# A change to a kernel

A Trainium2 kernel in raw Bass. Each change is traced through the code before it is run; then its result is given, and at the end why.

## The kernel

This version passes the check below. Parts that the changes do not touch are left out, as marked.

~~~python
from contextlib import ExitStack
import concourse.bass as bass
from concourse import mybir
F32 = mybir.dt.float32
F32R = mybir.dt.float32r
BF16 = mybir.dt.bfloat16
U32 = mybir.dt.uint32
ALU = mybir.AluOpType
ACT = mybir.ActivationFunctionType
AX_X = mybir.AxisListType.X
P = 128
UNROLL = 4
FEATURE_EPS = 1e-6
DEN_EPS = 1e-6
LN_EPS = 1e-5
MASKED = -1e30
WINDOW = 64
HALVES = 4
ACT_JOBS = ([("s1", a, 1) for a in range(4)] + [("kx2", 0, 1), ("qx2", 0, 2)] + [("s2t", a, 3) for a in range(4)]
            + [("qx", 0, 0), ("kx", 0, 0), ("pv1", 0, 1), ("pv2", 0, 3), ("qm", 0, 2)])
DVE_JOBS = [("xT", 0, 0), ("x2T", 0, 4), ("qkv", 0, 0), ("lg", 0, 4), ("rk", 0, 4), ("y1", 0, 1),
            ("y2", 0, 3), ("y1T", 0, 1), ("y2T", 0, 3), ("o1", 0, 1), ("o2", 0, 3)]
class Step:
    def __init__(self, n, i=None, batches=32):
        self.n, self.i, self.batches = n, i, batches
    def has(self, lag):
        return 0 <= self.n - lag < self.batches
    def lin(self, value, per_step):
        return value if self.i is None else self.i * (per_step * UNROLL) + value
    def batch(self, lag):
        return self.lin(self.n - lag, 1)
    def slot(self, lag, ring):
        return (self.n - lag) % ring
    def upto(self, lag, per_batch=1, back=0, extra=0):
        if self.n - lag - back < 0:
            return None
        return self.lin((self.n - lag - back + 1) * per_batch + extra, per_batch)
    def landed(self, lag, per_batch, ring, back=0):
        if self.n - lag - back < 0:
            return None
        return self.lin(per_batch * ((self.n - lag - back) // ring + 1), per_batch // ring)
    def job(self, jobs, name, u, lag, back=0):
        at = [k for k, j in enumerate(jobs) if j[0] == name and j[1] == u][0]
        step = self.n - lag - back + jobs[at][2]
        if self.n - lag - back < 0:
            return None
        return self.lin(step * len(jobs) + at + 1, len(jobs))
class Seq:
    def __init__(self, eng, sem, per_step, behind):
        self.eng, self.sem, self.n, self.per_step, self.i, self.behind = eng, sem, 0, per_step, None, behind
    def mark(self, ins):
        self.n += 1
        ins.then_inc(self.sem, 1)
        return self.n
    def wait(self, mark=None, alone=False):
        n = self.n if mark is None else mark
        n = n if self.i is None else self.i * (self.per_step * UNROLL) + n
        wait(self.eng, self.sem, n, self.behind if alone else None)
def wait(eng, sem, value, behind=None):
    if sem is None or value is None or (isinstance(value, int) and value <= 0):
        return
    eng.wait_ge(sem, value)
    if behind is not None and not isinstance(value, int):
        eng.sem_inc(behind, 1)
def decoder(nc, x, ctx_in, qkv_w, qkv_b, out_w, out_b, proj_w, proj_b, wg, W1, b1, W2, b2, out):
    B, T, D = x.shape
    E, _, F = W1.shape
    HD = 8
    H = D // HD
    G = P // (HALVES * HD)
    NA = H // G
# ... lines 72 to 74 left out
    N = B * T
    CAP = int(N / E * 1.25) + 1
    ER = 112
    ET = -(-CAP // ER)
    CAPP = ER * ET
    HALF = -(-CAP // 2)
    USED = 2 * HALF
    TRASH = E * CAPP
    FC = F // P
    LAST = 4
    LOOP = (2 * UNROLL, B)
    SCALE = float(HD) ** -0.5
    BIG = 1e6
# ... lines 88 to 95 stand in the diff
            return ctx.enter_context(nc.sbuf_tensor(name, shape, dt))
        def ring(name, n, shape, dt=F32):
            return [sb(f"{name}{k}", shape, dt) for k in range(n)]
        def sem(name):
            return ctx.enter_context(nc.semaphore(name))
        act_bank = [ctx.enter_context(nc.psum_tensor(f"act_bank{k}", [P, 512], F32)) for k in range(4)]
        max_bank = [ctx.enter_context(nc.psum_tensor(f"max_bank{k}", [P, 512], F32)) for k in range(2)]
        dve_bank = [ctx.enter_context(nc.psum_tensor(f"dve_bank{k}", [P, 512], F32)) for k in range(2)]
        ident = sb("ident", [P, P])
        identb = sb("identb", [P, P], BF16)
# ... lines 106 to 112 stand in the diff
        wqkvT = sb("wqkvT", [P, 3 * D])
        woT = sb("woT", [P, D])
        wpT = sb("wpT", [P, D])
        wg_sb = sb("wg_sb", [P, E])
        b1_rows = sb("b1_rows", [E * FC, P])
# ... lines 118 to 121 left out
        b2b = sb("b2b", [P, E, D])
# ... lines 123 to 139 left out
        A1, P2 = scores[0:2], scores[2:4]
# ... lines 141 to 163 left out
        r2 = sb("r2", [P, D])
        st2 = sb("st2", [P, 6])
# ... lines 166 to 174 stand in the diff
        lexp = sb("lexp", [P, E])
        esum = ring("esum", 2, [P, 1])
        cand = sb("cand", [P, E])
        top = ring("top", 2, [P, 1])
        oh = ring("oh", 2, [P, E], BF16)
# ... lines 180 to 185 left out
        over = sb("over", [P, 1])
        slot2 = sb("slot2", [P, 1])
# ... lines 188 to 198 stand in the diff
            return [arena[0:rows, at + k * d0 * d1:at + (k + 1) * d0 * d1].rearrange("p (a b) -> p a b", a=d0)
# ... lines 200 to 215 stand in the diff
        consts = sem("consts")
        setup_full = sem("setup_full")
        setup_done = sem("setup_done")
        act_full = sem("act_full")
        act_done = sem("act_done")
        max_full = sem("max_full")
# ... lines 222 to 228 stand in the diff
        v2_ready = sem("v2_ready")
        spread_zero = sem("spread_zero")
# ... lines 231 to 237 left out
        x1_ready = sem("x1_ready")
        x1b_ready = sem("x1b_ready")
# ... lines 240 to 246 stand in the diff
        slot_ready = sem("slot_ready")
        scattered = [sem(f"scattered{k}") for k in range(4)]
# ... lines 249 to 251 left out
        eb_in = [sem(f"eb_in{k}") for k in range(3)]
        t_full = sem("t_full")
        t_done = sem("t_done")
        h_full = sem("h_full")
# ... lines 256 to 273 stand in the diff
            return act_bank[(s.n * len(ACT_JOBS) + at) % 4]
        def dve_slot(s, name):
            at = [k for k, j in enumerate(DVE_JOBS) if j[0] == name][0]
# ... lines 277 to 312 stand in the diff
            sp.dma_start(w_rows[:, 4, :], proj_w).then_inc(weights_in, 16)
            sp.dma_start(wg_sb[:], wg).then_inc(weights_in, 16)
# ... lines 315 to 318 left out
            sp.dma_start(b2b[:], b2.unsqueeze(0).broadcast_to([P, E, D])).then_inc(weights_in, 16)
            for k in range(1, 4):
# ... lines 321 to 330 stand in the diff
                    sp.dma_start(copy[part, j].bitcast(F32), src[part].bitcast(F32)).then_inc(landing, 16)
            def step(s):
                if s.has(1):
                    k = s.slot(1, 2)
                    wait(sp, act_done, s.job(ACT_JOBS, "kx2", 0, 1), passed)
                    wait(sp, max_full, s.upto(1, NA, 2), passed)
                    spread(s, KE2[k], KT2[s.slot(1, 4)], ke_in[k], 3 * HD)
                if s.n >= 1 and (s.i is not None or s.n + 3 < B):
                    k = s.slot(-3, 4)
                    wait(sp, dve_full, s.job(DVE_JOBS, "xT", 0, 1), passed)
                    wait(sp, xb_ready, s.upto(1), passed)
                    wait(sp, kx2_ready, s.upto(1), passed)
                    wait(sp, v2_ready, s.upto(1), passed)
                    if s.i is None:
                        load_batch(s.n + 3, k)
                    else:
                        b = s.batch(-3)
                        sp.dma_start(X[k][:], x[bass.ds(b, 1)].rearrange("o t d -> (o t) d")).then_inc(x_in[k], 16)
                        sp.dma_start(C[k][:], ctx_in[bass.ds(b, 1)].rearrange("o t d -> (o t) d")).then_inc(x_in[k], 16)
                if s.has(0):
                    k = s.slot(0, 2)
                    wait(sp, act_done, s.job(ACT_JOBS, "qx", 0, 0), passed)
                    wait(sp, act_full, s.job(ACT_JOBS, "s1", NA - 1, 0, 2), passed)
                    spread(s, QE[k], QT[k], qe_in[k], VW)
                if s.has(2):
                    k = s.slot(2, 2)
# ... lines 357 to 364 stand in the diff
            def expert_rows(e):
                sp.dma_start(EB[e % 3][:], buf[e * CAPP:(e + 1) * CAPP, :].rearrange("(c p) d -> p c d", p=ER)).then_inc(
                    eb_in[e % 3], 16)
            expert_weights(0)
            expert_weights(1)
            for k in range(4):
                sp.wait_ge(scattered[k], 16 * (B // 4))
# ... lines 372 to 393 stand in the diff
            g.memset(zeros[:], 0.0).then_inc(consts, 1)
            g.memset(ident[:], 0.0).then_inc(consts, 1)
            g.memset(identb[:], 0.0).then_inc(consts, 1)
# ... lines 397 to 404 stand in the diff
            g.affine_select(out=upto_t[:], in_=upto_t[:], compare_op=ALU.is_ge, fill=0.0, base=0,
# ... lines 406 to 412 stand in the diff
                last = g.memset(rank_w[:, e:e + 1], float(E - e))
            last.then_inc(consts, 1)
            for k in range(2):
                g.memset(V1[k][:], 0.0)
                g.memset(QX2[k][:].bitcast(F32), 0.0)
                g.memset(KX2[k][:].bitcast(F32), -1.0)
# ... lines 419 to 426 stand in the diff
            pool.wait_ge(consts, CONSTS)
            pool.wait_ge(weights_in, 16 * 9)
            own = Seq(pool, pool_own, 2, passed)
# ... lines 430 to 433 left out
            def step(s):
                if s.has(2):
# ... lines 436 to 447 stand in the diff
                    wait(pool, var1_ready, s.upto(0, 1, 2), passed)
                    g.tensor_tensor(xb[s.slot(0, 2)][:], X[k][:], outb[:], ALU.add).then_inc(xb_ready, 1)
                if s.has(0):
                    kx, c = KX2[s.slot(0, 2)], heads(C[s.slot(0, 4)][:])
                    wait(pool, act_full, s.job(ACT_JOBS, "kx2", 0, 0, 2), passed)
                    own.mark(g.tensor_copy(kx[:, :, 0:3:2, :], twice(c)))
                    own.wait()
                    g.tensor_tensor(kx[:, :, 1, :], c, kx[:, :, 0, :].bitcast(F32), ALU.subtract).then_inc(kx2_ready, 1)
                if s.has(2):
                    qx = QX2[s.slot(2, 2)][:, :, 3, :]
                    m = mx[s.slot(2, 2)][:].unsqueeze(2)
                    wait(pool, max_done, s.upto(2, NA), passed)
                    wait(pool, act_full, s.job(ACT_JOBS, "qx2", 0, 2), passed)
                    own.mark(g.tensor_copy(qx[:, :, 0:1], m))
                    own.wait()
                    g.tensor_tensor(qx[:, :, 1:2], m, qx[:, :, 0:1].bitcast(F32), ALU.subtract).then_inc(qm_ready, 1)
                if s.has(4):
                    k = s.slot(4, 4)
# ... lines 466 to 472 stand in the diff
                if s.has(1):
                    wait(pool, var1_ready, s.upto(1), passed)
                    g.tensor_tensor(rs1[:], ve1[:], minus_half[:, 0:1], ALU.pow).then_inc(rstd1_ready, 1)
# ... lines 476 to 513 stand in the diff
            pe.wait_ge(weights_in, 16 * 9)
            for k in range(4):
                pe.transpose(max_bank[0][:, k * P:(k + 1) * P], w_rows[:, k, :], ident[:])
            pe.transpose(max_bank[1][:, 0:P], w_rows[:, 4, :], ident[:])
            pe.transpose(max_bank[1][:, P:P + E * FC], b1_rows[:], ident[0:E * FC, 0:E * FC]).then_inc(setup_full, 1)
            pe.wait_ge(setup_done, 1)
            def act_take(s, name, u=0):
                at = [k for k, j in enumerate(ACT_JOBS) if j[0] == name and j[1] == u][0]
# ... lines 522 to 525 left out
            def dve_take(s, name):
                at = [k for k, j in enumerate(DVE_JOBS) if j[0] == name][0]
# ... lines 528 to 531 left out
            def transposed(s, name, src, lag, ready, value):
# ... lines 533 to 537 left out
                for a in range(NA):
                    mm = pe.transpose(bank[:, a * P:(a + 1) * P],
# ... lines 540 to 546 left out
            def weighted(s, name, lag, scores, V):
                if not s.has(lag):
                    pe.drain().then_inc(act_full, 1)
# ... lines 550 to 559 stand in the diff
                mm.then_inc(act_full, 1)
            def maxima(s, groups):
                if not s.has(2):
# ... lines 563 to 573 left out
            def turned(s, name, lag, src, product):
# ... lines 575 to 578 left out
                for a in range(NA):
                    mm = pe.transpose(bank[:, a * P:(a + 1) * P], src[:, a, :], ident[:])
                mm.then_inc(dve_full, 1)
            def step(s):
                bank = small(s, "xT", 0)
                if bank is not None:
                    k = s.slot(0, 4)
                    wait(pe, x_in[k], s.landed(0, LOADED, 4))
                    pe.transpose(bank[:, 0:P], X[k][:], ident[:]).then_inc(dve_full, 1)
                for a in range(NA):
                    if not s.has(1):
# ... lines 590 to 606 stand in the diff
                    pe.matmul(bank[:, 0:3 * D], xT[s.slot(0, 2)][:], wqkvT[:], start=True, stop=True).then_inc(dve_full, 1)
                bank = small(s, "lg", 4)
                if bank is not None:
                    wait(pe, dve_done, s.job(DVE_JOBS, "x2T", 0, 4))
                    pe.matmul(bank[:, 0:E], x2T[s.slot(4, 2)][:], wg_sb[:], start=True, stop=True).then_inc(dve_full, 1)
# ... lines 612 to 639 left out
                for name, lag, product, y in (("y1T", 1, "y1", y1), ("y2T", 3, "y2", y2)):
                    bank = small(s, name, lag)
                    if bank is not None:
                        wait(pe, dve_done, s.job(DVE_JOBS, product, 0, lag))
                        pe.transpose(bank[:, 0:P], y[s.slot(lag, 2)][:].rearrange("p h d -> p (h d)"),
                                     ident[:]).then_inc(dve_full, 1)
                for name, lag, product, yT, w in (("o1", 1, "y1T", y1T, woT), ("o2", 3, "y2T", y2T, wpT)):
                    bank = small(s, name, lag)
# ... lines 648 to 654 stand in the diff
            pe.wait_ge(max_done, B * G)
            TB = [(0, 4), (4, ET)]
            def turn_rows(e):
                pe.wait_ge(eb_in[e % 3], 16 * (e // 3 + 1))
                for n, (c0, c1) in enumerate(TB):
# ... lines 660 to 666 stand in the diff
                pe.wait_ge(t_done, 2 * e + 2)
                pe.wait_ge(w_in[e % 2], 32 * (e // 2 + 1))
                rows = ebT[e % 2][:].rearrange("p c r -> p (c r)")
# ... lines 670 to 676 left out
            def second_layer(e):
                pe.wait_ge(h_done, 2 * FC * (e + 1))
                for c in range(ET):
                    n, rows = e * ET + c, tile_rows(c)
                    if n >= 2:
                        pe.wait_ge(y_done, n - 1)
                    for f in range(FC):
                        mm = pe.matmul(max_bank[n % 2][0:rows, 0:D], hT[e % 2][:, f, c * ER:c * ER + rows],
# ... lines 685 to 693 left out
        def _(act):
# ... lines 695 to 702 left out
            def step(s):
                for a in range(NA):
                    if not s.has(1):
                        act.drain().then_inc(act_done, 1)
                        continue
# ... lines 708 to 715 stand in the diff
                move(s, "qx2", 2, QT2[s.slot(2, 2)], (max_full, s.upto(2, NA, 2)))
                for a in range(NA):
                    if not s.has(3):
                        act.drain().then_inc(act_done, 1)
# ... lines 720 to 728 left out
                if s.has(4):
                    k = s.slot(4, 2)
                    wait(act, logits_ready, s.upto(4))
                    wait(act, slot_ready, s.upto(4, 1, 2))
# ... lines 733 to 741 stand in the diff
                    nc.scalar.copy(V2[s.slot(1, 4)][:, :, 0:HD],
                                   C[s.slot(1, 4)][:].rearrange("p (h d) -> p h d", d=HD)).then_inc(v2_ready, 1)
                move(s, "pv1", 1, yx1, (dve_full, s.job(DVE_JOBS, "y1", 0, 1, 1)))
# ... lines 745 to 751 stand in the diff
                        j = 2 * FC * e + 2 * f + half
                        act.wait_ge(h_full, j + 1)
                        if j % (2 * FC) == 0 and e >= 2:
                            act.wait_ge(y_full, (e - 1) * ET)
# ... lines 756 to 761 stand in the diff
            dve.wait_ge(weights_in, 16 * 9)
            dve.wait_ge(setup_full, 1)
            dve.wait_ge(consts, CONSTS)
            v.tensor_copy(wqkvT[:], max_bank[0][:, 0:3 * D])
# ... lines 766 to 770 left out
            for tile in QE + KE2 + QME:
                last = v.memset(tile[:].bitcast(F32), 0.0)
# ... lines 773 to 803 left out
            def residuals(s):
                parts = [("o1", 1, r1, st1, mv1, ve1, xb[s.slot(1, 2)], xb_ready, var1_ready),
                         ("o2", 3, r2, st2, mv2, ve2, x1b[s.slot(3, 4)], x1b_ready, var2_ready)]
                for name, lag, r, _, _, _, base, ready, _ in parts:
# ... lines 808 to 811 left out
                    wait(dve, ready, s.upto(lag))
                    v.tensor_tensor(r[:], dve_slot(s, name)[:, 0:D], base[:], ALU.add).then_inc(dve_done, 1)
                parts = [part for part in parts if s.has(part[1])]
                marks = []
# ... lines 816 to 823 stand in the diff
                    v.tensor_scalar(ve[:], mv[:, 1:2], LN_EPS, None, ALU.add).then_inc(ready, 1)
            def step(s):
                moved(s, "xT", 0, xT[s.slot(0, 2)])
                if s.has(2):
# ... lines 828 to 834 left out
                    own.mark(v.tensor_copy(qx[:, :, 0:2, :], xx.unsqueeze(2).broadcast_to([P, H, 2, HD])))
                    own.wait()
                    v.tensor_tensor(qx[:, :, 2, :], xx, qx[:, :, 0, :].bitcast(F32), ALU.subtract).then_inc(qx2_ready, 1)
# ... lines 838 to 849 stand in the diff
                    wait(dve, dve_full, s.job(DVE_JOBS, "qkv", 0, 0))
                    own.mark(v.tensor_tensor(qkz[:], bank[:, 0:2 * D], qkvb[:, 0:2 * D], ALU.add))
                    wait(dve, act_full, s.job(ACT_JOBS, "pv1", 0, 0, 2))
# ... lines 853 to 862 left out
                    for stack, high, low, z in ((QX, slice(0, 2), slice(2, 4), qk[:, 0:D]),
                                                (KX, slice(0, 4, 2), slice(1, 4, 2), qk[:, D:2 * D])):
                        last = v.tensor_tensor(stack[s.slot(0, 2)][:, :, low, :], twice(z),
# ... lines 866 to 894 left out
                if s.has(4):
# ... lines 896 to 905 left out
                    own.mark(v.tensor_scalar(over[:], rank[:], float(CAP), BIG, ALU.is_gt, ALU.mult))
                    own.mark(v.tensor_tensor(slot1[:], slot0[:], rank[:], ALU.add))
                    own.mark(v.tensor_scalar(valid[:], rank[:], float(CAP), None, ALU.is_le))
                    wait(dve, esum_ready, s.upto(4))
# ... lines 910 to 921 stand in the diff
                normed(s)
# ... lines 923 to 929 stand in the diff
                    if n == 0 and e >= 2:
# ... lines 931 to 969 stand in the diff
    import numpy as _np
# ... lines 971 to 984 left out
~~~

## The check

Each version is built for the chip and then run in the instruction-level simulator with its race detector on. The run must end, and the outputs must be finite and agree with the reference within bounds. A version can fail by a data race, a semaphore race, a deadlock, NaN or inf, wrong values, a read of memory that it has not written, or a refusal by the build. The simulator fills memory that was never written with NaN and refuses most reads of bytes that still belong to an earlier tile.

## Change 1, to the kernel above

~~~diff
--- before.py
+++ after.py
@@ -88,8 +88,8 @@
     assert T == P and D == P and USED <= CAPP and B % UNROLL == 0
     def tile_rows(c):
         return min(ER, USED - c * ER)
-    buf = nc.dram_tensor("expert_in", [TRASH, D], F32, kind="Internal").ap()
-    ybuf = nc.dram_tensor("expert_out", [TRASH + 1, D], F32, kind="Internal").ap()
+    GATE, TOKEN, DR = D, D + 1, D + 2
+    buf = nc.dram_tensor("expert_in", [TRASH, DR], F32, kind="Internal").ap()
     ctx = ExitStack()
     with ctx:
         def sb(name, shape, dt=F32):
@@ -106,7 +106,8 @@
         upto_t = sb("upto_t", [P, P], BF16)
         onesb = sb("onesb", [P, P], BF16)
         window = sb("window", [P, NA, P], BF16)
-        zeros = sb("zeros", [P, TRASH // 8])
+        later = sb("later", [P, G, P], BF16)
+        zeros = sb("zeros", [P, TRASH * DR // P // 10])
         minus_half = sb("minus_half", [P, 4])
         rank_w = sb("rank_w", [P, E])
         w_rows = sb("w_rows", [P, 5, D])
@@ -166,9 +167,12 @@
         mv2 = sb("mv2", [P, 2])
         ve2 = sb("ve2", [P, 1])
         rs2 = sb("rs2", [P, 1])
-        x2 = ring("x2", 4, [P, D])
+        x2 = ring("x2", 4, [P, DR])
+        fbv = sb("fbv", [P, 1])
+        fbe = sb("fbe", [P, 1])
+        fbs = ring("fbs", 2, [P, 1])
+        fb = ring("fb", 2, [P, D])
         x2T = ring("x2T", 2, [P, P])
-        x2_all = sb("x2_all", [P, B, D])
         lg = ring("lg", 2, [P, E])
         lmax = sb("lmax", [P, 1])
         nlmax = ring("nlmax", 2, [P, 1])
@@ -188,11 +192,9 @@
         valid = sb("valid", [P, 1])
         rsum = sb("rsum", [P, 1])
         sidx = ring("sidx", 4, [P, 1], U32)
-        gidx_all = sb("gidx_all", [P, B], U32)
-        gate_all = sb("gate_all", [P, B])
         w1_sb = ring("w1_sb", 2, [P, F])
         w2_sb = ring("w2_sb", 2, [P, FC, D])
-        EB = ring("EB", 3, [ER, ET, D])
+        EB = ring("EB", 3, [ER, ET, DR])
         def late(at, rows, d0, d1):
             end = at + 2 * d0 * d1
             assert end <= 4 * SC
@@ -200,16 +202,19 @@
                     for k in range(2)], end
         ebT, end = late(0, P, ET, ER)
         hT, end = late(end, P, FC, USED)
-        yE, end = late(end, ER, ET, D)
-        GR = 4
-        gi = ring("gi", 8, [P, 1], U32)
-        gy, end = late(0, P, GR, D)
-        r3, end = late(end, P, GR, D)
-        st3 = sb("st3", [P, GR, 6])
-        mv3 = ring("mv3", 2, [P, GR, 2])
-        ve3 = ring("ve3", 2, [P, GR])
-        rs3 = ring("rs3", 2, [P, GR])
-        ot, end = late(end, P, GR, D)
+        xg, end = late(end, ER, ET, D)
+        GT = 2
+        GROUPS = E * ET // GT
+        PER = ET // GT
+        r3 = ring("r3", 2, [ER, ET, D])
+        ot = ring("ot", 4, [ER, GT, D])
+        unfilled = sb("unfilled", [ER, ET])
+        idx = ring("idx", 3, [ER, ET], U32)
+        st3 = sb("st3", [ER, GT, 6])
+        mv3 = ring("mv3", 2, [ER, ET, 2])
+        ve3 = ring("ve3", 2, [ER, ET])
+        rs3 = ring("rs3", 2, [ER, ET])
+        nm3 = ring("nm3", 2, [ER, ET])
         weights_in = sem("weights_in")
         zeros_out = sem("zeros_out")
         x_in = [sem(f"x_in{k}") for k in range(4)]
@@ -222,7 +227,6 @@
         max_done = sem("max_done")
         dve_full = sem("dve_full")
         dve_done = sem("dve_done")
-        causal = sem("causal")
         xb_ready = sem("xb_ready")
         qkx_ready = sem("qkx_ready")
         kx2_ready = sem("kx2_ready")
@@ -240,7 +244,9 @@
         var2_ready = sem("var2_ready")
         rstd2_ready = sem("rstd2_ready")
         x2_ready = sem("x2_ready")
-        x2_kept = sem("x2_kept")
+        fbs_ready = sem("fbs_ready")
+        fb_ready = sem("fb_ready")
+        fb_out = [sem(f"fb_out{k}") for k in range(2)]
         logits_ready = sem("logits_ready")
         esum_ready = sem("esum_ready")
         oh_ready = sem("oh_ready")
@@ -256,18 +262,14 @@
         h_done = sem("h_done")
         y_full = sem("y_full")
         y_done = sem("y_done")
-        ye_out = [sem(f"ye_out{k}") for k in range(2)]
         passed = sem("passed")
-        gi_ready = sem("gi_ready")
-        gathered = [sem(f"gathered{k}") for k in range(2)]
+        idx_ready = sem("idx_ready")
         var3_ready = sem("var3_ready")
         rstd3_ready = sem("rstd3_ready")
         ot_ready = sem("ot_ready")
         comb_own = sem("comb_own")
-        out_done = [sem(f"out_done{k}") for k in range(2)]
-        CONSTS = 15
-        COMB = 3 * GR
-        NW = 14
+        out_done = [sem(f"out_done{k}") for k in range(4)]
+        CONSTS = 17
         block = ctx.enter_context(nc.Block())
         def act_slot(s, name, u, lag):
             at = [k for k, j in enumerate(ACT_JOBS) if j[0] == name and j[1] == u][0]
@@ -277,36 +279,14 @@
             return dve_bank[(s.n * len(DVE_JOBS) + at) % 2]
         def lag_of(jobs, name):
             return [j[2] for j in jobs if j[0] == name][0]
-        def run(eng, step, loop_end=LOOP[1]):
-            for n in range(LOOP[0]):
-                step(Step(n))
-            with eng.Fori(0, (loop_end - LOOP[0]) // UNROLL) as i:
-                for k in range(UNROLL):
-                    step(Step(LOOP[0] + k, i))
-            for n in range(loop_end, B + LAST):
-                step(Step(n))
-        def run_own(eng, own, step):
-            for n in range(LOOP[0]):
-                step(Step(n))
-            start = own.n
-            with eng.Fori(0, (LOOP[1] - LOOP[0]) // UNROLL) as i:
-                own.i = i
-                for k in range(UNROLL):
-                    step(Step(LOOP[0] + k, i))
-            assert own.n - start == own.per_step * UNROLL, (own.n - start, own.per_step)
-            own.i = None
-            own.n = start + own.per_step * (LOOP[1] - LOOP[0])
-            for n in range(LOOP[1], B + LAST):
-                step(Step(n))
+        def run(step):
+            for n in range(B + LAST):
+                step(Step(n, None, B))
         @block.sync
         def _(sp):
             def load_batch(b, k):
                 sp.dma_start(X[k][:], x[b]).then_inc(x_in[k], 16)
                 sp.dma_start(C[k][:], ctx_in[b]).then_inc(x_in[k], 16)
-            for count in (gi_ready, var3_ready):
-                sp.sem_inc(count, 1)
-            for k in range(2):
-                sp.sem_inc(out_done[k], 16)
             sp.dma_start(w_rows[:, 0:3, :], qkv_w.rearrange("(k p) d -> p k d", p=P)).then_inc(weights_in, 16)
             load_batch(0, 0)
             sp.dma_start(w_rows[:, 3, :], out_w).then_inc(weights_in, 16)
@@ -321,10 +301,9 @@
                 load_batch(k, k)
             sp.wait_ge(consts, 1)
             zview = buf.rearrange("n d -> (n d)").rearrange("(p f) -> p f", p=P)
-            part = TRASH // 8
-            for k in range(8):
+            part = TRASH * DR // P // 10
+            for k in range(10):
                 sp.dma_start(zview[:, k * part:(k + 1) * part], zeros[:]).then_inc(zeros_out, 16)
-            sp.dma_start(ybuf[TRASH:TRASH + 1, :], zeros[0:1, 0:D]).then_inc(zeros_out, 16)
             def spread(s, copy, src, landing, rows):
                 for j in range(G):
                     part = slice(VW * j, VW * j + rows)
@@ -357,8 +336,12 @@
                     wait(sp, act_done, s.job(ACT_JOBS, "qm", 0, 2), passed)
                     wait(sp, act_full, s.job(ACT_JOBS, "s2t", NA - 1, 2, 2), passed)
                     spread(s, QME[k], QM2[k], qme_in[k], VW)
+                if s.has(4):
+                    b = s.batch(4)
+                    wait(sp, fb_ready, b + 1)
+                    sp.dma_start(out[b], fb[b % 2][:]).then_inc(fb_out[b % 2], 16)
             sp.wait_ge(spread_zero, 1)
-            run(sp, step, B - UNROLL)
+            run(step)
             def expert_weights(e):
                 sp.dma_start(w1_sb[e % 2][:], W1[e]).then_inc(w_in[e % 2], 16)
                 sp.dma_start(w2_sb[e % 2][:], W2[e].rearrange("(c p) d -> p c d", p=P)).then_inc(w_in[e % 2], 16)
@@ -372,22 +355,15 @@
             for e in range(3):
                 expert_rows(e)
             for e in range(E):
-                if e + 3 < E:
-                    sp.wait_ge(t_full, 2 * e + 2)
-                    expert_rows(e + 3)
                 if e + 2 < E:
                     sp.wait_ge(y_full, (e + 1) * ET)
                     expert_weights(e + 2)
-                sp.wait_ge(y_done, (e + 1) * ET)
-                sp.dma_start(ybuf[e * CAPP:(e + 1) * CAPP, :].rearrange("(c p) d -> p c d", p=ER),
-                             yE[e % 2][:]).then_inc(ye_out[e % 2], 16)
-            with sp.Fori(0, B // GR // 2) as i:
-                for k in range(2):
-                    wait(sp, ot_ready, i * (2 * GR) + (k + 1) * GR, passed)
-                    dst = out[bass.ds(i * (2 * GR) + k * GR, GR)]
-                    sp.dma_start(dst.rearrange("b t d -> t b d"), ot[k][:]).then_inc(out_done[k], 16)
-            for k in range(2):
-                sp.wait_ge(out_done[k], 16 * (B // GR // 2) + 16)
+                if e + 3 < E:
+                    sp.wait_ge(y_done, (e + 1) * ET)
+                    sp.wait_ge(idx_ready, e + 1)
+                    expert_rows(e + 3)
+            for k in range(4):
+                sp.wait_ge(out_done[k], 16 * GT * (GROUPS // 4))
         @block.gpsimd
         def _(pool):
             g = nc.gpsimd
@@ -397,8 +373,9 @@
             g.memset(upto_t[:], 1.0).then_inc(consts, 1)
             g.memset(onesb[:], 1.0).then_inc(consts, 1)
             g.memset(window[:], 0.0).then_inc(consts, 1)
+            g.memset(later[:], 0.0).then_inc(consts, 1)
             g.memset(minus_half[:], -0.5).then_inc(consts, 1)
-            pool.wait_ge(consts, 7)
+            pool.wait_ge(consts, 8)
             diag = dict(pattern=[[-1, P]], channel_multiplier=1, base=0)
             g.affine_select(out=ident[:], in_=ident[:], compare_op=ALU.not_equal, fill=1.0, **diag).then_inc(consts, 1)
             g.affine_select(out=identb[:], in_=identb[:], compare_op=ALU.not_equal, fill=1.0, **diag).then_inc(consts, 1)
@@ -406,7 +383,9 @@
                             pattern=[[1, P]], channel_multiplier=-1).then_inc(consts, 1)
             g.affine_select(out=window[:], in_=window[:], compare_op=ALU.is_ge, fill=MASKED, base=WINDOW,
                             pattern=[[0, NA], [1, P]], channel_multiplier=-1).then_inc(consts, 1)
-            pool.wait_ge(consts, 11)
+            g.affine_select(out=later[:], in_=later[:], compare_op=ALU.is_ge, fill=MASKED, base=0,
+                            pattern=[[0, G], [1, P]], channel_multiplier=-1).then_inc(consts, 1)
+            pool.wait_ge(consts, 13)
             g.affine_select(out=window[:], in_=window[:], compare_op=ALU.is_ge, fill=MASKED, base=WINDOW,
                             pattern=[[0, NA], [-1, P]], channel_multiplier=1).then_inc(consts, 1)
             for e in range(E):
@@ -419,8 +398,10 @@
                 g.memset(carry[k][:], 0.0)
             for k in range(4):
                 last = g.memset(V2[k][:], 0.0)
+                g.iota(x2[k][:, TOKEN:TOKEN + 1], pattern=[[0, 1]], base=1 + k * P, channel_multiplier=1,
+                       allow_small_or_imprecise_dtypes=True)
             last.then_inc(consts, 1)
-            pool.wait_ge(consts, 14)
+            pool.wait_ge(consts, 16)
             for tile in V1 + V2:
                 last = g.memset(tile[:, :, HD:HD + 1], 1.0)
             last.then_inc(consts, 1)
@@ -436,12 +417,6 @@
                     wait(pool, x1_ready, s.upto(2), passed)
                     wait(pool, var2_ready, s.upto(2, 1, 4), passed)
                     g.tensor_tensor(x1b[s.slot(2, 4)][:], x1[s.slot(2, 2)][:], projb[:], ALU.add).then_inc(x1b_ready, 1)
-                if s.has(1):
-                    for a in range(NA):
-                        wait(pool, act_done, s.job(ACT_JOBS, "s1", a, 1), passed)
-                        sc = A1[s.slot(1, 2)][:, a]
-                        g.affine_select(out=sc, in_=sc, compare_op=ALU.is_ge, fill=0.0, base=0,
-                                        pattern=[[0, G], [1, P]], channel_multiplier=-1).then_inc(causal, 1)
                 if s.has(0):
                     k = s.slot(0, 4)
                     wait(pool, x_in[k], s.landed(0, LOADED, 4), passed)
@@ -466,7 +441,7 @@
                     wait(pool, x2_ready, s.upto(4), passed)
                     wait(pool, slot_ready, s.upto(4), passed)
                     if s.n == 4:
-                        pool.wait_ge(zeros_out, 16 * 9)
+                        pool.wait_ge(zeros_out, 16 * 10)
                     g.indirect_dma_start(out=buf, out_offset=bass.IndirectOffsetOnAxis(ap=sidx[k][:], axis=0),
                                          in_=x2[k][:], in_offset=None, bounds_check=TRASH - 1,
                                          oob_is_err=False).then_inc(scattered[k], 16)
@@ -476,38 +451,44 @@
                 if s.has(3):
                     wait(pool, var2_ready, s.upto(3), passed)
                     g.tensor_tensor(rs2[:], ve2[:], minus_half[:, 0:1], ALU.pow).then_inc(rstd2_ready, 1)
-            run_own(pool, own, step)
-            pool.wait_ge(zeros_out, 16 * 9)
+                    wait(pool, rstd2_ready, s.upto(3))
+                    own.mark(g.tensor_scalar(fbv[:], mv2[:, 1:2], rs2[:], rs2[:], ALU.mult, ALU.mult))
+                    own.wait()
+                    own.mark(g.tensor_scalar(fbe[:], fbv[:], LN_EPS, None, ALU.add))
+                    own.wait()
+                    wait(pool, fb_ready, s.upto(3, 1, 2))
+                    g.tensor_tensor(fbs[s.slot(3, 2)][:], fbe[:], minus_half[:, 0:1], ALU.pow).then_inc(fbs_ready, 1)
+            run(step)
+            def root(n):
+                e, c = n // PER, n % PER * GT
+                pool.wait_ge(var3_ready, n + 1)
+                if e >= 2:
+                    pool.wait_ge(ot_ready, (e - 1) * ET)
+                own.mark(g.tensor_tensor(rs3[e % 2][:, c:c + GT], ve3[e % 2][:, c:c + GT], minus_half[0:ER, 0:GT], ALU.pow))
+                own.wait()
+                for t in range(c, c + GT):
+                    last = g.tensor_scalar(nm3[e % 2][:, t:t + 1], mv3[e % 2][:, t, 0:1], rs3[e % 2][:, t:t + 1], -1.0,
+                                           ALU.mult, ALU.mult)
+                last.then_inc(rstd3_ready, 1)
+            def scatter(n):
+                e = n // PER
+                pool.wait_ge(idx_ready, e + 1)
+                for t in range(GT):
+                    c = n * GT % ET + t
+                    rows = tile_rows(c)
+                    pool.wait_ge(ot_ready, n * GT + t + 1)
+                    g.indirect_dma_start(out=out.rearrange("b t d -> (b t) d"),
+                                         out_offset=bass.IndirectOffsetOnAxis(ap=idx[e % 3][0:rows, c:c + 1], axis=0),
+                                         in_=ot[n % 4][0:rows, t, :], in_offset=None, bounds_check=N - 1,
+                                         oob_is_err=False).then_inc(out_done[n % 4], 16)
             for k in range(2):
-                pool.wait_ge(ye_out[k], 16 * (E // 2))
-            pool.wait_ge(slot_ready, B)
-            def at(i, per_pass, first):
-                return first if i is None else i * per_pass + first
-            def gather(n, i=None):
-                k = n % 2
-                if n > 0:
-                    wait(pool, var3_ready, at(i, 2, n), passed)
-                for c in range(GR):
-                    g.tensor_copy(gi[k * GR + c][:],
-                                  gidx_all[:, bass.ds(at(i, 2 * GR, n * GR + c), 1)]).then_inc(gi_ready, 1)
-                for c in range(GR):
-                    wait(pool, gi_ready, at(i, 2 * GR, n * GR + c + 2), passed)
-                    g.indirect_dma_start(out=gy[k][:, c, :], out_offset=None, in_=ybuf,
-                                         in_offset=bass.IndirectOffsetOnAxis(ap=gi[k * GR + c][:], axis=0),
-                                         bounds_check=TRASH, oob_is_err=False).then_inc(gathered[k], 16)
-            def root(n, i=None):
-                k = n % 2
-                wait(pool, var3_ready, at(i, 2, n + 2), passed)
-                g.tensor_tensor(rs3[k][:], ve3[k][:], minus_half[:, 0:GR], ALU.pow).then_inc(rstd3_ready, 1)
-            GROUPS = B // GR
-            gather(0)
-            with pool.Fori(0, GROUPS // 2 - 1) as i:
-                for n in range(2):
-                    gather(n + 1, i)
-                    root(n, i)
-            gather(GROUPS - 1)
-            root(GROUPS - 2)
-            root(GROUPS - 1)
+                pool.wait_ge(fb_out[k], 16 * (B // 2))
+            for n in range(GROUPS):
+                root(n)
+                if n >= PER:
+                    scatter(n - PER)
+            for n in range(GROUPS - PER, GROUPS):
+                scatter(n)
         @block.tensor
         def _(pe):
             pe.wait_ge(consts, CONSTS)
@@ -550,10 +531,7 @@
                     return
                 bank = act_take(s, name)
                 for a in range(NA):
-                    if name == "pv1":
-                        wait(pe, causal, s.upto(lag, NA, 0, a + 1 - NA))
-                    else:
-                        wait(pe, act_done, s.job(ACT_JOBS, "s2t", a, lag))
+                    wait(pe, act_done, s.job(ACT_JOBS, "s1" if name == "pv1" else "s2t", a, lag))
                     for j in range(G):
                         mm = pe.matmul(bank[VW * j:VW * (j + 1), a * P:(a + 1) * P], V[:, a * G + j, :],
                                        scores[:, a, j, :], start=True, stop=True, tile_position=(0, VW * j))
@@ -590,17 +568,18 @@
                         pe.drain().then_inc(act_full, 1)
                         continue
                     bank = act_take(s, "s1", a)
+                    pe.matmul(bank[:], identb[:], later[:].rearrange("p j c -> p (j c)"), start=True, stop=False)
                     if a == 0:
                         wait(pe, act_done, s.job(ACT_JOBS, "kx", 0, 1))
                         wait(pe, qe_in[s.slot(1, 2)], s.landed(1, SPREAD, 2))
                     pe.matmul(bank[:], KT[s.slot(1, 2)][:, a, :], QE[s.slot(1, 2)][:, :, a, :],
-                              start=True, stop=True).then_inc(act_full, 1)
+                              start=False, stop=True).then_inc(act_full, 1)
                 transposed(s, "kx2", KX2[s.slot(1, 2)], 1, kx2_ready, s.upto(1))
                 transposed(s, "qx2", QX2[s.slot(2, 2)], 2, qx2_ready, s.upto(2))
                 bank = small(s, "x2T", 4)
                 if bank is not None:
                     wait(pe, x2_ready, s.upto(4))
-                    pe.transpose(bank[:, 0:P], x2[s.slot(4, 4)][:], ident[:]).then_inc(dve_full, 1)
+                    pe.transpose(bank[:, 0:P], x2[s.slot(4, 4)][:, 0:D], ident[:]).then_inc(dve_full, 1)
                 bank = small(s, "qkv", 0)
                 if bank is not None:
                     wait(pe, dve_done, s.job(DVE_JOBS, "xT", 0, 0))
@@ -648,7 +627,7 @@
                     if bank is not None:
                         wait(pe, dve_done, s.job(DVE_JOBS, product, 0, lag))
                         pe.matmul(bank[:, 0:D], yT[s.slot(lag, 2)][:], w[:], start=True, stop=True).then_inc(dve_full, 1)
-            run(pe, step)
+            run(step)
             STEPS = B + LAST
             pe.wait_ge(act_done, STEPS * len(ACT_JOBS))
             pe.wait_ge(dve_done, STEPS * len(DVE_JOBS))
@@ -660,7 +639,7 @@
                     if e > 0:
                         pe.wait_ge(t_done, 2 * e - 1 + n)
                     for c in range(c0, c1):
-                        mm = pe.transpose(dve_bank[n][:, (c - c0) * ER:(c - c0 + 1) * ER], EB[e % 3][:, c, :],
+                        mm = pe.transpose(dve_bank[n][:, (c - c0) * ER:(c - c0 + 1) * ER], EB[e % 3][:, c, 0:D],
                                           ident[0:ER, 0:ER])
                     mm.then_inc(t_full, 1)
             def first_layer(e):
@@ -708,8 +687,8 @@
                     wait(act, act_full, s.job(ACT_JOBS, "s1", a, 1))
                     if a == 0:
                         wait(act, act_full, s.job(ACT_JOBS, "pv1", 0, 1, 2))
-                    nc.scalar.copy(A1[s.slot(1, 2)][:, a].rearrange("p j t -> p (j t)"),
-                                   act_slot(s, "s1", a, 1)[:]).then_inc(act_done, 1)
+                    nc.scalar.activation(A1[s.slot(1, 2)][:, a].rearrange("p j t -> p (j t)"),
+                                         act_slot(s, "s1", a, 1)[:], ACT.Relu).then_inc(act_done, 1)
                 k = s.slot(1, 2)
                 move(s, "kx2", 1, KT2[s.slot(1, 4)], (act_full, s.job(ACT_JOBS, "s2t", NA - 1, 1, 4)),
                      (ke_in[k], s.landed(1, SPREAD, 2, 4)))
@@ -733,9 +712,12 @@
                     nc.scalar.activation(lexp[:], lg[k][:], ACT.Exp, bias=nlmax[k][:],
                                          accum_out=esum[k][:]).then_inc(esum_ready, 1)
                 if s.has(4):
-                    wait(act, x2_ready, s.upto(4), passed)
-                    nc.scalar.copy(x2_all[:, bass.ds(s.batch(4), 1), :].rearrange("p o d -> p (o d)"),
-                                   x2[s.slot(4, 4)][:]).then_inc(x2_kept, 1)
+                    b = s.batch(4)
+                    wait(act, x2_ready, b + 1)
+                    wait(act, fbs_ready, b + 1)
+                    wait(act, fb_out[b % 2], 16 * (b // 2))
+                    nc.scalar.activation(fb[b % 2][:], x2[b % 4][:, 0:D], ACT.Copy, scale=fbs[b % 2][:]).then_inc(
+                        fb_ready, 1)
                 if s.has(1):
                     wait(act, x_in[s.slot(1, 4)], s.landed(1, LOADED, 4))
                     wait(act, act_full, s.job(ACT_JOBS, "pv2", 0, 1, 4))
@@ -745,7 +727,18 @@
                 move(s, "pv2", 3, yx2, (dve_full, s.job(DVE_JOBS, "y2", 0, 3, 1)))
                 k = s.slot(2, 2)
                 move(s, "qm", 2, QM2[k], (qme_in[k], s.landed(2, SPREAD, 2, 2)))
-            run(act, step)
+            run(step)
+            def scaled(n):
+                e = n // PER
+                act.wait_ge(rstd3_ready, n + 1)
+                if n >= 4:
+                    act.wait_ge(out_done[n % 4], 16 * GT * (n // 4))
+                for t in range(GT):
+                    c = n * GT % ET + t
+                    rows = tile_rows(c)
+                    nc.scalar.activation(ot[n % 4][0:rows, t, :], r3[e % 2][0:rows, c, :], ACT.Identity,
+                                         bias=nm3[e % 2][0:rows, c:c + 1],
+                                         scale=rs3[e % 2][0:rows, c:c + 1]).then_inc(ot_ready, 1)
             for e in range(E):
                 for f in range(FC):
                     for half in range(2):
@@ -756,6 +749,11 @@
                         nc.scalar.activation(hT[e % 2][:, f, half * HALF:(half + 1) * HALF],
                                              act_bank[j % 4][:, 0:HALF], ACT.Gelu,
                                              bias=b1T[:, e * FC + f:e * FC + f + 1]).then_inc(h_done, 1)
+                if e > 0:
+                    for n in range((e - 1) * PER, e * PER):
+                        scaled(n)
+            for n in range((E - 1) * PER, E * PER):
+                scaled(n)
         @block.vector
         def _(dve):
             v = nc.vector
@@ -816,8 +814,10 @@
                 for name, lag, r, st, *_ in parts:
                     wait(dve, dve_done, s.job(DVE_JOBS, name, 0, lag))
                     marks.append(own.mark(v.bn_stats(st[:], r[:])))
-                for k, (_, _, _, st, mv, *_) in enumerate(parts):
+                for k, (name, _, _, st, mv, *_) in enumerate(parts):
                     own.wait(marks[k], alone=True)
+                    if name == "o2":
+                        wait(dve, fbs_ready, s.upto(3, 1, 1))
                     marks[k] = own.mark(v.bn_aggr(mv[:], st[:]))
                 for k, (_, _, _, _, mv, ve, _, _, ready) in enumerate(parts):
                     own.wait(marks[k])
@@ -838,12 +838,15 @@
                 if s.has(4):
                     wait(dve, rstd2_ready, s.upto(4))
                     wait(dve, dve_full, s.job(DVE_JOBS, "x2T", 0, 4, 4))
-                    wait(dve, x2_kept, s.upto(4, 1, 4))
+                    wait(dve, fb_ready, s.upto(4, 1, 4))
                     if s.upto(4, 1, 4) is not None:
                         q = (s.n - 4) // 4
                         wait(dve, scattered[s.slot(4, 4)], 16 * q if s.i is None else s.i * 16 + 16 * q)
-                    v.tensor_scalar(x2[s.slot(4, 4)][:], r2[:], mv2[:, 0:1], rs2[:], ALU.subtract,
+                    v.tensor_scalar(x2[s.slot(4, 4)][:, 0:D], r2[:], mv2[:, 0:1], rs2[:], ALU.subtract,
                                     ALU.mult).then_inc(x2_ready, 1)
+                    if s.n - 4 >= 4:
+                        token = x2[s.slot(4, 4)][:, TOKEN:TOKEN + 1]
+                        v.tensor_scalar(token, token, float(4 * P), None, ALU.add)
                 moved(s, "x2T", 4, x2T[s.slot(4, 2)])
                 if s.has(0):
                     bank = dve_slot(s, "qkv")
@@ -910,12 +913,11 @@
                     own.mark(v.reciprocal(rsum[:], esum[k][:]))
                     own.wait()
                     own.mark(v.tensor_tensor(slot2[:], slot1[:], over[:], ALU.add))
-                    v.tensor_tensor(gate_all[:, bass.ds(b, 1)], rsum[:], valid[:], ALU.mult)
+                    own.mark(v.tensor_tensor(x2[s.slot(4, 4)][:, GATE:GATE + 1], rsum[:], valid[:], ALU.mult))
                     own.wait()
                     if s.upto(4, 1, 4) is not None:
                         q = (s.n - 4) // 4
                         wait(dve, scattered[s.slot(4, 4)], 16 * q if s.i is None else s.i * 16 + 16 * q)
-                    v.tensor_scalar(gidx_all[:, bass.ds(b, 1)], slot2[:], float(TRASH), None, ALU.min)
                     v.tensor_copy(sidx[s.slot(4, 4)][:], slot2[:]).then_inc(slot_ready, 1)
                 else:
                     dve.drain().then_inc(dve_done, 1)
@@ -923,7 +925,7 @@
                 moved(s, "y1T", 1, y1T[s.slot(1, 2)])
                 moved(s, "y2T", 3, y2T[s.slot(3, 2)])
                 residuals(s)
-            run_own(dve, own, step)
+            run(step)
             def rows_turned(e):
                 for n, (c0, c1) in enumerate([(0, 4), (4, ET)]):
                     dve.wait_ge(t_full, 2 * e + n + 1)
@@ -931,39 +933,64 @@
                         dve.wait_ge(h_full, 2 * FC * (e - 1))
                     v.tensor_copy(ebT[e % 2][:, c0:c1, :].rearrange("p c r -> p (c r)"),
                                   dve_bank[n][:, 0:(c1 - c0) * ER]).then_inc(t_done, 1)
+            def token_rows(e):
+                token = EB[e % 3][:, :, TOKEN]
+                own.mark(v.tensor_scalar(unfilled[:], token, 0.0, BIG, ALU.is_equal, ALU.mult))
+                own.wait()
+                for k in range(4):
+                    left = [n for n in range(GROUPS) if n % 4 == k and n // PER < e - 2]
+                    if left:
+                        dve.wait_ge(out_done[k], 16 * GT * len(left))
+                v.scalar_tensor_tensor(out=idx[e % 3][:], in0=token, scalar=-1.0, in1=unfilled[:],
+                                       op0=ALU.add, op1=ALU.add).then_inc(idx_ready, 1)
+            def gated(e):
+                dve.wait_ge(eb_in[e % 3], 16 * (e // 3 + 1))
+                for c in range(ET):
+                    rows = tile_rows(c)
+                    mark = own.mark(v.scalar_tensor_tensor(
+                        out=xg[e % 2][0:rows, c, :], in0=b2b[0:rows, e, :], scalar=EB[e % 3][0:rows, c, GATE:GATE + 1],
+                        in1=EB[e % 3][0:rows, c, 0:D], op0=ALU.mult, op1=ALU.add))
+                return mark
+            def summed(i, gate_mark):
+                e, c = i // ET, i % ET
+                rows = tile_rows(c)
+                dve.wait_ge(y_full, i + 1)
+                own.wait(gate_mark)
+                if c == 0 and e >= 2:
+                    dve.wait_ge(ot_ready, (e - 1) * ET)
+                v.scalar_tensor_tensor(out=r3[e % 2][0:rows, c, :], in0=max_bank[i % 2][0:rows, 0:D],
+                                       scalar=EB[e % 3][0:rows, c, GATE:GATE + 1], in1=xg[e % 2][0:rows, c, :],
+                                       op0=ALU.mult, op1=ALU.add).then_inc(y_done, 1)
+            def stats(i):
+                e, c = i // ET, i % ET
+                rows = tile_rows(c)
+                dve.wait_ge(y_done, i + 1)
+                return own.mark(v.bn_stats(st3[0:rows, i % GT, :], r3[e % 2][0:rows, c, :]))
+            def spread_of(i, mark):
+                e, c = i // ET, i % ET
+                rows = tile_rows(c)
+                own.wait(mark)
+                own.mark(v.bn_aggr(mv3[e % 2][0:rows, c, :], st3[0:rows, i % GT, :]))
+                if i % GT == GT - 1:
+                    own.wait()
+                    v.tensor_scalar(ve3[e % 2][:, c + 1 - GT:c + 1], mv3[e % 2][:, c + 1 - GT:c + 1, 1], LN_EPS, None,
+                                    ALU.add).then_inc(var3_ready, 1)
             rows_turned(0)
-            for e in range(E):
-                if e + 1 < E:
-                    rows_turned(e + 1)
-                for c in range(ET):
-                    n, rows = e * ET + c, tile_rows(c)
-                    dve.wait_ge(y_full, n + 1)
-                    if c == 0 and e >= 2:
-                        dve.wait_ge(ye_out[e % 2], 16 * (e // 2))
-                    v.tensor_tensor(yE[e % 2][0:rows, c, :], max_bank[n % 2][0:rows, 0:D], b2b[0:rows, e, :],
-                                    ALU.add).then_inc(y_done, 1)
-            with dve.Fori(0, B // GR // 2) as i:
-                for k in range(2):
-                    dve.wait_ge(gathered[k], i * (16 * GR) + 16 * GR)
-                    dve.wait_ge(x2_kept, B)
-                    for c in range(GR):
-                        b = i * (2 * GR) + (k * GR + c)
-                        v.scalar_tensor_tensor(out=r3[k][:, c, :], in0=gy[k][:, c, :], scalar=gate_all[:, bass.ds(b, 1)],
-                                               in1=x2_all[:, bass.ds(b, 1), :].rearrange("p o d -> p (o d)"),
-                                               op0=ALU.mult, op1=ALU.add).then_inc(comb_own, 1)
-                    for c in range(GR):
-                        dve.wait_ge(comb_own, i * (2 * COMB) + (k * COMB + c + 1))
-                        v.bn_stats(st3[:, c, :], r3[k][:, c, :]).then_inc(comb_own, 1)
-                    for c in range(GR):
-                        wait(dve, comb_own, i * (2 * COMB) + (k * COMB + GR + c + 1), passed)
-                        v.bn_aggr(mv3[k][:, c, :], st3[:, c, :]).then_inc(comb_own, 1)
-                    dve.wait_ge(comb_own, i * (2 * COMB) + (k + 1) * COMB)
-                    v.tensor_scalar(ve3[k][:], mv3[k][:, :, 1], LN_EPS, None, ALU.add).then_inc(var3_ready, 1)
-                    dve.wait_ge(rstd3_ready, i * 2 + (k + 1))
-                    dve.wait_ge(out_done[k], i * 16 + 16)
-                    for c in range(GR):
-                        v.tensor_scalar(ot[k][:, c, :], r3[k][:, c, :], mv3[k][:, c, 0:1], rs3[k][:, c:c + 1],
-                                        ALU.subtract, ALU.mult).then_inc(ot_ready, 1)
+            for i in range(E * ET):
+                if i > 0:
+                    mark = stats(i - 1)
+                if i % ET == 0:
+                    if i > 0:
+                        spread_of(i - 1, mark)
+                    gate_mark = gated(i // ET)
+                    token_rows(i // ET)
+                    if i // ET + 1 < E:
+                        rows_turned(i // ET + 1)
+                    summed(i, gate_mark)
+                else:
+                    summed(i, gate_mark)
+                    spread_of(i - 1, mark)
+            spread_of(E * ET - 1, stats(E * ET - 1))
 _INS = ['x', 'ctx_1024', 'L0_attn_qkv_w', 'L0_attn_qkv_b', 'L0_attn_out_w', 'L0_attn_out_b',
         'L0_xattn_W_proj', 'L0_xattn_b_proj', 'L0_ffn_wg', 'L0_ffn_W1', 'L0_ffn_b1', 'L0_ffn_W2', 'L0_ffn_b2']
 def kernel(**inputs):
~~~

### Trace

1. Hunks in order.
- DRAM: `buf` rows become `DR = D + 2`; `ybuf` goes.
- SBUF: `later`, resized `zeros`, `x2` with GATE and TOKEN columns, `fbv/fbe/fbs/fb`; `x2_all`, `gidx_all`, `gate_all` go; `EB` widened.
- Late buffers: `xg`, `r3`, `ot`, `unfilled`, `idx`, `mv3`, `ve3`, `rs3`, `nm3`, now `[ER, ...]`.
- Semaphores: `causal`, `x2_kept`, `ye_out`, `gi_ready`, `gathered` go; `fbs_ready`, `fb_ready`, `fb_out`, `idx_ready` come; `out_done` becomes four; `CONSTS = 17`.
- `run` is unrolled over B + 4 steps.
- SP: ten zero fills, `fb` stores, new expert loop.
- Pool: `later`, token iota, `fbs`, `root`, `scatter`.
- PE: mask matmul before s1; slices `0:D`.
- ACT: Relu, `fb`, `scaled`.
- DVE: token and gate columns, `token_rows`, `gated`, `summed`, `stats`, `spread_of`.

2. Sizes. `batches=32` gives B = 32 and N = 4096. E is not printed. TB's second half `(4, ET)` must fit a 512-column bank, so ET is at most 8 and more than 4; E = 8 fits: CAP = 641, ET = 6, CAPP = 672, HALF = 321, USED = 642, TRASH = 5376. Then PER = 3 and GROUPS = 24. The zero fill has 5376·130/128 = 5460 columns, ten parts of 546, exact. `tile_rows(5) = min(112, 642 - 560) = 82`; tiles 0 to 4 have 112 rows. Removing `x2_all` frees 16 KiB per partition, more than `r3` (6 KiB), `ot` (4 KiB), `later` (1 KiB) and `fb` (1 KiB) add, so space closes.

3. Constants. Memsets: zeros, ident, identb, upto_t, onesb, window, later, minus_half = 8, matching the wait. Five selects make 13; second window select 14, rank_w 15, the memset batch 16, ones 17. This equals CONSTS. The last iota follows the instruction that carries count 16, but precedes the one that carries 17 on the Pool FIFO, and DVE waits for 17.

4. Causal mask. Does Relu alter kept scores? The old path copied and zeroed t < p. `later` holds 0 for t ≥ p and -1e30 otherwise. The new first matmul has `start=True, stop=False` over the entire bank, and the second `start=False`, so the masked elements go to 0. Kept scores are unchanged only if nonnegative; FEATURE_EPS and DEN_EPS indicate positive features, but those lines are left out. `weighted` now waits on `act_done` for "s1", the instruction that writes A1, in place of `causal`. Order closes.

5. Fallback chain. Pool at step n: `rs2`, wait `rstd2_ready`, `fbv`, wait, `fbe`, wait, `fbs`. For batch 2 it waits `fb_ready >= 1`, freeing `fbs[0]`. DVE waits `fbs_ready` for the preceding batch before `bn_aggr` overwrites `mv2`. ACT waits `x2_ready`, `fbs_ready`, and `fb_out[b % 2]` at 16·(b//2); batch 2 waits 16. SP stores after `fb_ready >= b + 1`. DVE overwrites `x2` after `fb_ready` of batch b - 4. No cycle: each wait points to an earlier step.

6. Token and gate. Slot k starts at 1 + 128k + p and gains 512 on every reuse, after `scattered[k]`. Both writes precede the `sidx` copy that increments `slot_ready` on the DVE queue, and the gate has `own.wait()`. Scatter waits `slot_ready`. An overflowing token has slot above 1e6 and is dropped, leaving `fb` in `out`; an unfilled row has idx 999999, also dropped.

7. Expert-phase waits. Could DVE, ACT and Pool form a cycle? `summed` for e = 2, c = 0 waits `ot_ready >= 6`. ACT makes those after the Gelus of expert 1, on `rstd3_ready` 1 to 3. Pool makes those from `var3_ready` 1 to 3, and DVE made the third at i = 6, before i = 12. `scaled(4)` waits `out_done[0] >= 32`, from `scatter(0)`, issued after `root(3)`; `root(3)` needs only var3 4, produced in expert 1. At e = 3, `token_rows` waits for expert 0's scatters, needing roots of expert 1. No cycle appears. PE's order is left out in part. The four `out_done` counts are not mixed, because `scaled(n)` admits group n only after group n - 4 has fully landed.

8. EB reuse. `expert_rows(3)` waits `y_done >= 6` and `idx_ready >= 1`. `gated(0)`, the six `summed` reads, and PE's transposes feeding them all precede those counts. Closed. `out` ordering also closes: Pool waits for both `fb_out` at 256 before scattering.

9. Partial tile through the statistics. For i = 5, `rows = 82`: `summed` writes `r3[0][0:82, 5, :]`, `bn_stats` writes `st3[0:82, 1, :]`, and `bn_aggr` writes `mv3[0][0:82, 5, :]`. Then, with i % 2 = 1,
`v.tensor_scalar(ve3[e % 2][:, c + 1 - GT:c + 1], mv3[e % 2][:, c + 1 - GT:c + 1, 1], ...)`
reads `mv3[0][:, 4:6, 1]` over all 112 partitions. Who wrote partitions 82 to 111 of column 5? `mv3` is a fresh `ring("mv3", 2, [ER, ET, 2])`, not a slice of `arena`, so no earlier scores lie there. The only printed writer is that `bn_aggr`, with `0:rows`. No hunk adds a memset for it; omitted DVE setup lines are the same ones that served the old `mv3`, which was written in full and needed none.

10. Does anything skip this read? No branch does: i = 5 is always reached, in expert 0. A different E giving a partial last tile would behave alike. DVE lanes work per partition, so 30 partitions read NaN fill. Pool's `root(2)` then reads `ve3[0][:, 4:6]` across 112 rows and `mv3[..., 0:1]`, making NaN in `rs3` and `nm3`. ACT's `scaled` slices `[0:rows]`, so `out` never receives the NaN.

11. Other full-height reads. `token_rows` and `turn_rows` read all of EB, which is filled by DMA from a zeroed `buf`. `unfilled` and `idx` are fully written. Only the statistics columns have the hole.

12. Ranking. Synchronisation, indices and space close on the printed lines. The certain fault is the whole-height read of `mv3` at the last tile of expert 0, where 30 partitions were never written. It does not depend on schedule. The output itself would be finite, so the forecast is that the simulator stops on the unwritten read; reporting it as NaN on the way is the near alternative.

Verdict before the run: it reads memory that it has not written, or goes out of bounds (chance of passing: 13 in 100).

### Result

The version read memory that it had not written, or went out of bounds.

~~~text
RuntimeError: Attempt to read data for sbuf tensor mv30 (id: 162) accessed memory that's partially uninitialized
~~~

## Trying a fix

Step 9 found this: `mv30` is `mv3[0]`, whose column 5 has only partitions 0 to 81 written when `ve3` is computed over 112. Zeroing both `mv3` tiles in Pool's setup also covers `root`'s full-height read, while keeping the grouped instructions.

~~~diff
--- before.py
+++ after.py
@@ -396,4 +396,5 @@
                 g.memset(QX2[k][:].bitcast(F32), 0.0)
                 g.memset(KX2[k][:].bitcast(F32), -1.0)
+                g.memset(mv3[k][:], 0.0)
                 g.memset(carry[k][:], 0.0)
             for k in range(4):
~~~

The memsets precede the Pool instruction that carries consts count 16, and DVE waits for 17, so no count changes. Spare rows hold variance 0, so `ve3` is 1e-5 and `rs3` and `nm3` stay finite; later experts leave those rows alone. No space is added. What remains is whatever the early stop hid: a race among the late buffers or scatters, or values changed by Relu. The waits examined close, so a pass is likely. Chance of passing: 81 in 100.

The patched version passed the check.

The run confirms that zeroing both `mv3` tiles closes the unwritten read, and that the early stop hid no second fault that this check reports; the patched version was not run on a chip. It cures the fault for both readers, `ve3` and Pool's `nm3`, and gives up no overlap and no part of the change. The 0 to 81 rests on E = 8, which is not printed.

## Why change 1 failed

The rule comes from the check: a version can fail by a read of memory that it has not written, even if nothing uses the value. Before the change, `bn_aggr(mv3[k][:, c, :], ...)` wrote all partitions.

On a chip (not run) no output would depend on the unwritten rows: `scaled` takes `[0:rows]` of `rs3` and `nm3`, and the Trainium skill's VectorE page calls each partition lane an independent pipeline. The memset gives those rows defined values that no output uses, so it satisfies the check and changes no result.

The trace in hindsight. Step 9 decided it, setting `bn_aggr`'s `0:rows` against the full-height read by `ve3`. A clause of step 5 is false: it says that each wait points to an earlier step, but at step n ACT waits for the `x2_ready` that DVE raises in the same step n, and SP for that step's `fb_ready`; no cycle follows from it, as the passing run shows. Expert 1 repeats the hole at i = 11 in the second tile, which the patch zeroes too. Step 2's E = 8 was a guess, since E is not printed. Step 4 rested on left-out lines for nonnegative features, and step 7 on PE lines partly left out. The patched version keeps both the Relu mask and the expert-phase waits, so those doubts close for the simulator. Step 10's NaN in `rs3` and `nm3` was not reached, because the read itself was refused.

To carry over. When a change cuts a tile's writes to `0:rows` for a partial last tile, compare every later whole-height read of that buffer, including the small statistics, with the partitions actually written.
